# A change to a kernel

A Trainium2 kernel in Tile. Each change is traced through the code before it is run; then its result is given, and at the end why.

## The inputs

The reference program's inputs, by name, type and shape:

~~~text
x: float32 [4, 192, 128, 128]
L0_conv_w_qkv: float32 [768, 192, 1, 1]
L0_conv_w_dw: float32 [768, 1, 3, 3]
L0_conv_w_proj: float32 [192, 192, 1, 1]
L0_conv_w_fc1: float32 [12, 192, 1, 1]
L0_conv_b_fc1: float32 [12]
L0_conv_w_fc2: float32 [192, 12, 1, 1]
L0_conv_b_fc2: float32 [192]
L0_conv_temperature: float32 [8, 1, 1]
L1_conv_pos_w: float32 [192, 1, 3, 3]
L1_conv_pos_b: float32 [192]
L1_conv_qkv_w: float32 [576, 192]
L1_conv_proj_w: float32 [192, 192]
~~~

## The kernel

This version passes the check below. Parts that the changes do not touch are left out, as marked.

~~~python
from contextlib import ExitStack
import concourse.bass as bass
import concourse.tile as tile
from concourse import mybir
from concourse._compat import with_exitstack
F32 = mybir.dt.float32
BF16 = mybir.dt.bfloat16
AF = mybir.ActivationFunctionType
ALU = mybir.AluOpType
AX = mybir.AxisListType
B, C, H, W = 4, 192, 128, 128
HEADS0 = 8
CH0 = C // HEADS0
RED = 12
NPX = H * W
HALF = 96
G = 64
NG = 3
RB = 4
NB = H // RB
PX = RB * W
# ... lines 22 to 24 left out
NT = 9
HD1 = 32
NS = NG * NT * 4
GT = NT * 4
QR = 28
STRIP = 32
# ... lines 31 to 36 left out
    def add(self, engine, rank, cost, run, after=(), shape=None, latency=LATENCY):
        op = dict(engine=engine, rank=rank, cost=cost, run=run, shape=shape, latency=latency, seq=len(self.ops))
        op.update(after=list(after), first=[], users=[], issued=[])
# ... lines 40 to 45 left out
        for (_, bufs), held in self.pools.items():
# ... lines 47 to 59 left out
        for engine in ENGINES:
# ... lines 61 to 102 left out
        at = (p * H + r) % size
# ... lines 104 to 110 left out
def reached(n, dy):
    p, i = divmod(n, NB)
    rows = [i * RB + o + dy for o in range(RB)]
# ... lines 114 to 117 left out
    def tile(self, shape, dtype, tag, name):
        at = self.given * self.width % self.whole.shape[1]
        self.given += 1
        return self.whole[:, at : at + self.width]
class Stage:
    def __init__(self, ctx, tc, prefix, sbuf, psum, pools={}, change=(0.13, 0.05)):
        self.nc, self.bufs = tc.nc, {**sbuf, **psum}
        self.schedule, self.tiles, self.written, self.readers = Schedule(*change), {}, {}, {}
# ... lines 126 to 133 left out
    def tile(self, tag, key, shape=(128, PX), dtype=F32):
        t = self.tiles[key] = self.pools[tag].tile(list(shape), dtype, tag=tag, name="_".join(map(str, key)))
        return t
# ... lines 137 to 144 left out
    def repeat(self, ring, kind, m, n, size, rank=None):
        if n * RB % size:
            return
        run = lambda: self.nc.scalar.copy(ring[m][:, size : size + SPARE, :], ring[m][:, 0:SPARE, :])
        after = self.written[kind, m, n] + self.readers.get((kind, m, n - size // RB), [])
        rank = after[0]["rank"] + 0.01 if rank is None else rank
        self.written[kind, m, n].append(self.schedule.add("ACT", rank, 0.55, (run,), after))
# ... lines 152 to 158 left out
FULL, COLS, ROWS, QUADS, QUARTERS = "128x128", "128x64", "64x128", "128x32", "64x64"
HALVES = [slice(0, G), slice(G, 128)]
EXTRA = 2 * B * CH0 + B
# ... lines 162 to 217 left out
PLACES = {
# ... lines 219 to 274 left out
def channel_attention_then_dilated_attention(ctx: ExitStack, tc: tile.TileContext, d, out: bass.AP):
# ... lines 276 to 278 left out
    dram = ctx.enter_context(tc.tile_pool(name="dram", bufs=1, space=bass.MemoryType.DRAM))
    def load(pool, name):
        t = pool.tile(list(d[name].shape), d[name].dtype, tag=name, name=name)
        nc.sync.dma_start(t, d[name])
        return t
    mix1, mix2, biases = [], [], []
    for b in range(B):
        mix1.append(const.tile([128, C], F32, tag=f"mix1{b}", name=f"mix1{b}"))
        mix2.append(const.tile([128, C], F32, tag=f"mix2{b}", name=f"mix2{b}"))
    for p in range(B // 2):
        biases.append(const.tile([128, NG], F32, tag=f"bias{p}", name=f"bias{p}"))
    qk_dram = dram.tile([H, 2 * C, B, W], F32, tag="qk_dram", name="qk_dram")
# ... lines 291 to 298 left out
        sums = []
# ... lines 300 to 320 left out
def project(tc, x, load, other_loads, sums, qk_dram, v_dram, v2_dram):
    nc = tc.nc
    with ExitStack() as ctx:
        wts = ctx.enter_context(tc.tile_pool(name="p1w", bufs=1))
# ... lines 325 to 336 left out
def plan_projection(nc, stage, x, wx, wx2, dwv, vboth, ring, sums, qk_dram, v_dram, v2_dram):
    add, hold, tile_of, tiles = stage.schedule.add, stage.hold, stage.tile, stage.tiles
# ... lines 339 to 343 left out
    def loads(n):
        im0, rows = place(n)
# ... lines 346 to 361 left out
    def shared_pair(n):
        for e in range(2):
            to = tile_of("pu", ("pu", n + e, 3, 2))
            of = tiles["xs", n + 1] if e else tiles["xt", n][:, 2, :]
# ... lines 366 to 368 left out
    def shared_tile(n):
        for im in range(2):
            to = tiles["pu", n, 3, 2][HALVES[im]]
            mm(to, wx[:, 2 * C + 128 :], tiles["xt", n][:, im, :], start=False, stop=True)
    def qk_evict(n, mt, im):
        us = tiles.get(("us", n, mt)) or tile_of("us", ("us", n, mt), (128, RB, 2, W))
        nc.scalar.copy(us[:, :, im, :], rows3(tiles.pop(("pu", n, mt, im))))
    def qk_store(n, mt):
        im0, rows = place(n)
        nc.sync.dma_start(
            qk_dram[rows, mt * 128 : (mt + 1) * 128, im0 : im0 + 2, :].rearrange("h c b w -> c h (b w)"),
            tiles.pop(("us", n, mt)).rearrange("p h b w -> p h (b w)"),
        )
    def v_evict(n, m):
        at = n * RB % RING
        nc.scalar.copy(ring[m][:, at : at + RB, 1 : W + 1], rows3(tiles.pop(("pu", n, 3, m))))
    by_row = lambda a: a.rearrange("p r b w -> p (r b) w")
    def centre(n, shared):
        at = n * RB % RING
        if shared:
            to, of = rows3(tile_of("v2", ("v", n, True))), ring[2][:, at : at + RB, 1 : W + 1]
        else:
            to, of = tile_of("pa", ("pa", n), (128, RB, 2, W)), vboth[:, at : at + RB, :, 1 : W + 1]
            to, of = by_row(to), by_row(of)
        nc.scalar.activation(to, of, AF.Copy, scale=dwv[:, 2 if shared else 0, 4:5])
    def tap(n, t, last):
        acc = tiles["pa", n]
        to = tile_of("v", ("v", n, False), (128, RB, 2, W)) if last else acc
        for at, length, o in runs(n, t // 3 - 1, RING, False):
            nc.vector.scalar_tensor_tensor(
                by_row(to[:, o : o + length]),
# ... lines 400 to 405 left out
    def side(n, t):
        to = tile_of("side", ("side", n, t))
        for at, length, o in runs(n, t // 3 - 1, RING, False):
            nc.scalar.activation(
                rows3(to)[:, o : o + length, :],
# ... lines 411 to 414 left out
    def side_sum(n, t):
        v, z = rows3(tiles["v", n, True]), rows3(tiles.pop(("side", n, t)))
        reach = runs(n, t // 3 - 1, RING, False)
        rows = slice(reach[0][2], reach[-1][2] + reach[-1][1])
        nc.gpsimd.tensor_add(v[:, rows, :], v[:, rows, :], z[:, rows, :])
    def v_store(n, shared):
        im0, rows = place(n)
        t = tiles.pop(("v", n, shared))
        if not shared:
            by_channel = lambda a: a.rearrange("c h b w -> c (h b w)")
            nc.sync.dma_start(by_channel(v_dram[im0 // 2, :, rows]), by_channel(t))
            return
        for im in range(2):
            nc.sync.dma_start(flat(v2_dram[im0 + im, :, rows, :]), t[HALVES[im], :])
    def totals(n):
        p, i = divmod(n, NB)
        nc.vector.tensor_reduce(sums[p][0][:, :, i : i + 1], tiles["xt", n], AX.X, ALU.add)
    def edges(n, k):
# ... lines 433 to 437 left out
    def edge_row(n, to, of):
        nc.vector.tensor_reduce(sums[n // NB][2][:, :, to : to + 1], tiles["xt", n][:, :, of : of + W], AX.X, ALU.add)
    def at(name, n, k=0):
        first, step = PLACES1.get(name) or PLACES1[f"{name}_{n % 2}"]
        return n + first + step * k
    load_ops, pairs = {}, {}
    def plan_products(n):
        if n % 2 == 0:
            for m in (n, n + 1):
                load_ops[m] = add("SP", at("loads", m), 0.5, (loads, m), latency=6.0)
            two = [load_ops[n], load_ops[n + 1]]
            pairs[n] = pairs[n + 1] = add("PE", at("shared_pair", n), 0.86, (shared_pair, n), two, QUARTERS)
# ... lines 450 to 453 left out
        for mt in range(4):
            kind = "_v" if mt == 3 else mt
            first, second = (first_half_v, second_half_v) if mt == 3 else (first_half, second_half)
            args = (n,) if mt == 3 else (n, mt)
            a = add("PE", at(f"first_half{kind}", n), 1.72, (first, *args), [load_op], FULL)
# ... lines 459 to 465 left out
            hold("us", evs[0], add("SP", at(f"qkst{mt}", n), 0.3, (qk_store, n, mt), evs, latency=5.0))
            evs[1]["first"].append(evs[0])
        last = add("PE", at("shared1", n), 0.86, (shared_tile, n), [shared], COLS)
        users.append(last)
        for m in range(3):
            ev = add("ACT", at(f"vev{m}", n), 0.54, (v_evict, n, m), [last if m == 2 else b])
            stage.fill("u", m, n, RING, ev)
            stage.repeat(ring, "u", m, n, RING)
            hold("pu", shared if m == 2 else a, ev)
        users.append(add("DVE", at("totals", n), 1.65, (totals, n), [load_op]))
        users += [add("POOL", at("edges", n, k), 0.2, (edges, n, k), [load_op]) for k in range(3)]
# ... lines 477 to 481 left out
    def first_half_v(n):
        for im in range(2):
            pu = tile_of("pu", ("pu", n, 3, im))
            mm(pu, wx[:, 2 * C : 2 * C + 128], tiles["xt", n][:, im, :], start=True, stop=False)
    def second_half_v(n):
        for im in range(2):
            w = wx2[HALVES[im], 2 * C : 2 * C + 128]
            mm(tiles["pu", n, 3, im], w, tiles["xt", n][HALVES[im], 2, :], start=False, stop=True)
    def plan_conv(n):
        prev = first = add("ACT", at("centre0", n), 1.1, (centre, n, False), latency=0.3)
# ... lines 492 to 495 left out
        for m in range(2):
            stage.read("u", m, n, 0, first)
        hold("pa", first, prev)
        store = add("SP", at("vst0", n), 0.3, (v_store, n, False), [prev], latency=5.0)
        hold("v", prev, store)
        prev = first = add("ACT", at("centre1", n), 0.66, (centre, n, True))
        stage.read("u", 2, n, 0, first)
# ... lines 503 to 508 left out
        hold("v2", first, store)
# ... lines 510 to 514 left out
def gate_bias(nc, st, ps_g, p, xsum, xcol, xrow, wl, wl2, dwl, fc1T, bfc1, fc2T, bfc2, wprojI, wprojT, bias):
    if p == 0:
        nc.vector.tensor_add(wprojI, wprojI, wprojT)
    small = lambda shape, name: st.tile(shape, F32, tag=name, name=f"{name}{p}")
    sums = lambda name: ps_g.tile([128, SM], F32, tag="sm", name=name)
    tot = small([128, 3], "tot")
    nc.vector.reduce_sum(tot, xsum, axis=AX.X)
    col = small([128, 3, 2], "col")
    nc.vector.reduce_sum(col, xcol, axis=AX.X)
    reach = small([128, 3, 3, 3], "reach")
    cut = small([128, 3, 3, 2], "cut")
    nc.vector.tensor_sub(reach[:, :, :, 1], tot.unsqueeze(2).to_broadcast([128, 3, 3]), xrow)
    for e, c in enumerate((1, 0)):
        nc.vector.tensor_copy(cut[:, :, :, e], col[:, :, c : c + 1].to_broadcast([128, 3, 3]))
        nc.vector.tensor_sub(cut[:, :, 0, e], cut[:, :, 0, e], xcol[:, :, c, H - 1])
        nc.vector.tensor_sub(cut[:, :, 2, e], cut[:, :, 2, e], xcol[:, :, c, 0])
        nc.vector.tensor_sub(reach[:, :, :, 2 * e], reach[:, :, :, 1], cut[:, :, :, e])
    yield
    taps = lambda a: a.rearrange("p y x -> p (y x)")
    lt = small([HALF, 2, 2, NT], "lt")
    for im in range(2):
        half = slice(im * G, (im + 1) * G)
        pl = sums(f"pl{p}_{im}")[:HALF, : 2 * NT].rearrange("p (m t) -> p m t", m=2)
        for m in range(2):
            cols = slice(m * HALF, (m + 1) * HALF)
            nc.tensor.matmul(pl[:, m, :], wl[:, cols], taps(reach[:, im]), start=True, stop=False)
            nc.tensor.matmul(pl[:, m, :], wl2[half, cols], taps(reach[half, 2]), start=False, stop=True)
        nc.vector.tensor_mul(lt[:, :, im, :], pl, dwl)
    pool = small([HALF, 2, 2], "pool")
    nc.vector.reduce_sum(pool, lt, axis=AX.X)
    nc.vector.tensor_scalar_mul(pool, pool, 1.0 / NPX)
    yield
# ... lines 547 to 551 left out
    yield
    pf2 = sums(f"pf2{p}")[:HALF, :4].rearrange("p (m b) -> p m b", m=2)
    for m in range(2):
        nc.tensor.matmul(pf2[:, m, :], fc2T[:, m * HALF : (m + 1) * HALF], hid, start=True, stop=True)
    gate, sig = small([HALF, 2, 2], "gate"), small([HALF, 2, 2], "sig")
    nc.vector.tensor_add(gate, pf2, bfc2.unsqueeze(2).to_broadcast([HALF, 2, 2]))
    nc.scalar.activation(sig, gate, AF.Sigmoid)
    nc.vector.tensor_mul(gate, gate, sig)
    yield
    pb = sums(f"pb{p}")[:, :NG]
    for im in range(2):
        half = slice(im * G, (im + 1) * G)
        for to, cols in ((pb[:, im : im + 1], slice(0, 128)), (pb[half, 2:3], slice(128, C))):
            for s in range(2):
                nc.tensor.matmul(to, wprojI[:, s, cols], gate[:, s, im : im + 1], start=s == 0, stop=s == 1)
    nc.vector.tensor_copy(bias, pb)
def channel_attention(tc, d, load, qk_dram, mix1, mix2, band_p, u_p, gate_p, lent, gates):
    nc = tc.nc
    with ExitStack() as ctx:
        q_p = ctx.enter_context(tc.tile_pool(name="paq", bufs=1))
        k_p = ctx.enter_context(tc.tile_pool(name="pak", bufs=1))
        wts = ctx.enter_context(tc.tile_pool(name="paw", bufs=1))
        cut_p = ctx.enter_context(tc.tile_pool(name="pac", bufs=1))
        few_p = ctx.enter_context(tc.tile_pool(name="pax", bufs=2))
        st = ctx.enter_context(tc.tile_pool(name="pas", bufs=1))
        fin = ctx.enter_context(tc.tile_pool(name="paf", bufs=1))
        ps_c = ctx.enter_context(tc.tile_pool(name="papc", bufs=7, space=bass.MemoryType.PSUM))
        ps_s = ctx.enter_context(tc.tile_pool(name="paps", bufs=1, space=bass.MemoryType.PSUM))
        bands = [band_p.tile([128, 4, 2, 3, STRIP], F32, tag=f"band{k}", name=f"band{k}") for k in range(2)]
        for band in bands:
            nc.gpsimd.memset(band, 0.0)
        logits = fin.tile([CH0, B, 2, CH0], F32, tag="logits", name="logits")
        nq = fin.tile([CH0, B, 2], F32, tag="nq", name="nq")
        nk = fin.tile([CH0, B, 2, CH0], F32, tag="nk", name="nk")
        def shifted(dx):
            return slice(max(0, 1 - dx), min(W, W + 1 - dx)), slice(max(0, dx - 1), min(W, W + dx - 1))
        def loaded(hd, which, j):
            c0 = which * C + hd * CH0 + j
            few = few_p.tile([STRIP, 4, 2, 3, STRIP], F32, tag="few", name=f"few{which}_{hd}_{j}")
            nc.sync.dma_start(
                few.rearrange("p e c x m -> p e (c x m)"),
                d["bands"][:, which * C + hd * CH0 : which * C + (hd + 1) * CH0]
                .rearrange("p (e c) x m -> p e (c x m)", e=4)[:, :, j * 3 * STRIP : (j + 2) * 3 * STRIP],
            )
            turn = 3 * (2 * hd + which) + j // 2
            if turn % 3 == 0:
                u = lent.rearrange("p (e c w) -> p e c w", e=4, c=2)
            else:
                u = u_p.tile([128, 4, 2, B * W], F32, tag="u", name=f"u{which}_{hd}_{j}")
            for e in range(4):
                first = c0 + e * (CH0 // 4)
                for r in range(4):
                    to = (r + e) % 4 * STRIP
                    nc.sync.dma_start(
                        u[to : to + STRIP, e].rearrange("p c w -> p (c w)"),
                        qk_dram[r * STRIP : (r + 1) * STRIP, first : first + 2].rearrange("h c b w -> h (c b w)"),
                    )
            if hd and len(bands) == 2:
                for k in range(2):
                    bands.append(gate_p.tile([128, 4, 2, 3, STRIP], F32, tag="xcol", name=f"band{2 + k}"))
                    nc.gpsimd.memset(bands[-1], 0.0)
            band = bands[turn % len(bands)]
            for i in range(4):
                group = slice(i * STRIP, (i + 1) * STRIP)
                nc.gpsimd.tensor_copy(band[group, :, :, :, 1 : STRIP - 1], few[:, :, :, :, 1 : STRIP - 1])
                for e, m in ((i, 0), ((i + 1) % 4, STRIP - 1)):
                    nc.gpsimd.tensor_copy(band[group, e, :, :, m : m + 1], few[:, e, :, :, m : m + 1])
            return band, u
        def convolve(band, u, e, c, pc, dx):
            to, of = shifted(dx)
            for r in range(4):
                at = slice((r + e) % 4 * STRIP, (r + e) % 4 * STRIP + STRIP)
                nc.tensor.matmul(
                    pc[r * STRIP : (r + 1) * STRIP, :, to],
                    band[at, e, c, dx, :],
                    u[at, e, c, :].rearrange("p (b w) -> p b w", w=W)[:, :, of],
                    start=dx == 1,
# ... lines 629 to 635 stand in the diff
            flat = stats.rearrange("p b c s -> p (b c) s")
            sq = st.tile([128, B, CH0], F32, tag=f"sq{which}", name=f"sq{which}_{hd}")
            sqf = sq.rearrange("p b c -> p (b c)")
            nc.vector.tensor_mul(flat[:, :, 1:5:3], flat[:, :, 1:5:3], flat[:, :, 1:5:3])
            nc.vector.tensor_add(sqf, flat[:, :, 1], flat[:, :, 4])
            nc.vector.tensor_scalar_mul(sqf, sqf, float(W // 2))
            nc.vector.tensor_add(sqf, sqf, flat[:, :, 2])
# ... lines 643 to 703 stand in the diff
                        if b:
                            mixes.pop()
                    if (b, v) == (3, W // 8):
                        sums = ps_s.tile([128, SM], F32, tag="sm", name=f"sm{hd}")
                        extra = sums[:two, EXTRA:].rearrange("p (b c) -> p b c", b=B)
                        for im in range(B):
                            for edge, cut in enumerate(cuts):
# ... lines 711 to 735 stand in the diff
            )
            for b in range(B):
# ... lines 738 to 744 stand in the diff
            by_image = lambda a: a.rearrange("p (b c) -> p b c", b=B)
            nc.vector.tensor_copy(logits[:, :, hd % 2, :], by_image(sm[:, : B * CH0]))
            nc.vector.tensor_copy(nk[:, :, hd % 2, :], by_image(sm[:, B * CH0 : 2 * B * CH0]))
            nc.vector.tensor_copy(nq[:, :, hd % 2], sm[:, 2 * B * CH0 : EXTRA])
        def finish(hd):
            rows, norm_q, norm_k = logits[:, :, hd % 2, :], nq[:, :, hd % 2], nk[:, :, hd % 2, :]
            wide = lambda a: a.unsqueeze(2).to_broadcast([CH0, B, CH0])
            for a in (norm_q, norm_k):
                nc.scalar.activation(a, a, AF.Sqrt)
            yield
            for a in (norm_q, norm_k):
                nc.vector.tensor_scalar_max(a, a, 1e-12)
                nc.vector.reciprocal(a, a)
            nc.vector.tensor_mul(norm_q, norm_q, tempr[:, hd : hd + 1].to_broadcast([CH0, B]))
            nc.vector.tensor_mul(rows, rows, norm_k)
            nc.vector.tensor_mul(rows, rows, wide(norm_q))
            top, tot = (fin.tile([CH0, B], F32, tag=t, name=f"{t}{hd}") for t in ("top", "tot"))
            nc.vector.tensor_reduce(top, rows, AX.X, ALU.max)
            nc.vector.tensor_sub(rows, rows, wide(top))
            nc.scalar.activation(rows, rows, AF.Exp)
            yield
            nc.vector.reduce_sum(tot, rows, axis=AX.X)
# ... lines 767 to 780 stand in the diff
                        nc.scalar.dma_start(mix1[b + e][hd * CH0 : hd * CH0 + low], mixed[:low, e, :])
                    if low < CH0:
                        at = G + hd * CH0 + low - 128
                        nc.scalar.dma_start(mix2[b + e][at : at + CH0 - low], mixed[low:, e, :])
                yield
        pending, mixes = [gate(ps_s) for gate in gates], []
        def step():
            while pending:
                try:
                    return next(pending[0])
                except StopIteration:
                    pending.pop(0)
# ... lines 793 to 799 stand in the diff
            for _, n, dx in order:
                which, j, e = n // CH0, n % CH0 // 4, n % 4
                if dx == 1:
                    if n % 8 == 0:
# ... lines 804 to 810 stand in the diff
                    continue
                evicted(fulls[which], stats[which], e * (CH0 // 4) + j, pcs.pop(n))
                if n % 4 == 3:
                    step()
                if n % CH0 == CH0 - 1:
# ... lines 816 to 823 stand in the diff
                head(hd)
            while pending:
                step()
            for left in mixes:
                for _ in left:
                    pass
def second_pass(tc, x, w2, xv_p, mix1, mix2, biases, v_dram, v2_dram, out):
    nc = tc.nc
    with ExitStack() as ctx:
        pool = lambda name, bufs, **kw: ctx.enter_context(tc.tile_pool(name=name, bufs=bufs, **kw))
        stage = Stage(
            ctx,
            tc,
            "p2",
            dict(
                xv=XV, y=3, y2=3, prod=4, middle=2, side=1, moved=1, term=4, acc=4, o=3, s_sb=1, e=2, mx=2, sm=2, e_sb=2,
            ),
            dict(pc=2, ex=2, q=1, pa=1, sc=1),
            dict(xv=xv_p),
            (0.12, 1.6704),
        )
        add, hold, tile_of, tiles = stage.schedule.add, stage.hold, stage.tile, stage.tiles
        fill, read, repeat, written = stage.fill, stage.read, stage.repeat, stage.written
# ... lines 847 to 849 left out
        def ring_of(name, rows, width):
            return rings.tile([128, rows + SPARE, width], F32, tag=name, name=name)
# ... lines 852 to 857 left out
        def at(name, n, k=0):
            first, step = PLACES[name]
            return n + first + step * k
        mm = nc.tensor.matmul
        def loads(n, j, im):
            p, i = divmod(n, NB)
            rows = slice(i * RB, (i + 1) * RB)
            flat = lambda a: a.rearrange("c h w -> c (h w)")
            t = tile_of("xv", ("xv", n, j, im))
            if j < 2:
                of = v_dram[p, :, rows, im, :] if j else x[2 * p + im, 0:128, rows, :]
                nc.sync.dma_start(rows3(t), of)
                return
            for e, of in enumerate((x[2 * p + im, 128:C], v2_dram[2 * p + im])):
                nc.sync.dma_start(t[HALVES[e]], flat(of[:, rows, :]))
        def h_product(n, m, j):
            p = n // NB
            ps = tile_of("pc", ("ph", n, m)) if j == 0 else tiles["ph", n, m]
            for im in range(2):
# ... lines 877 to 879 left out
                to, cols = (ps, slice(0, 128)) if m < 2 else (ps[HALVES[im]], slice(128, C))
                mm(to, w[:, cols], tiles["xv", n, j, im], start=j == 0, stop=j == 2)
# ... lines 882 to 889 left out
        def plan_h(n):
# ... lines 891 to 894 left out
            used = [[[], []] for _ in range(3)]
            for m in range(3):
                us, shape = (0.86, FULL) if m < 2 else (0.96, COLS)
                ops = [add("PE", at(f"h_product{m}", n, j), us, (h_product, n, m, j), shape=shape) for j in range(3)]
# ... lines 899 to 906 left out
                repeat(hring, "h", m, n, RING)
                hold("pc", ops[0], ev)
# ... lines 909 to 912 left out
        def centre(n):
            at = n * RB % RING
            to, of = tile_of("pa", ("pa", n), (128, RB, 2, W)), hboth[:, at : at + RB, :, 1 : W + 1]
            nc.scalar.activation(
                by_row(to), by_row(of), AF.Identity, bias=posb[:, 0:1], scale=posw[:, 0, 4:5]
            )
        def tap(n, t, last):
            acc = tiles["pa", n]
            to = tile_of("y", ("y", n), (128, RB, 2, W)) if last else acc
            if last:
                for im in range(2):
                    tiles["y", n, im] = to[:, :, im, :]
            for at, length, o in runs(n, t // 3 - 1, RING, False):
                nc.vector.scalar_tensor_tensor(
                    by_row(to[:, o : o + length]),
# ... lines 928 to 933 left out
        def moved(n, k, t):
            to = tile_of("moved", ("moved", n), (128, 2, RB, 2, W)) if k == 0 else tiles["moved", n]
            for at, length, o in runs(n, t // 3 - 1, RING, False):
                nc.scalar.activation(
                    by_row(to[:, k, o : o + length]),
# ... lines 939 to 942 left out
        def moved_sum(n, k):
            reach = runs(n, MOVED[1 - k] // 3 - 1, RING, False)
            flat = lambda a: a[:, reach[0][2] : reach[-1][2] + reach[-1][1]].rearrange("p r b w -> p (r b w)")
            of = tiles["moved", n]
            nc.gpsimd.dma_start(flat(tiles["y", n] if k else of[:, 0]), flat(of[:, 1 - k]), accum_op=ALU.add)
        def side(n, ty, tx):
            key = ("side", n, ty)
            to = tile_of("middle" if ty == 1 else "side", key, (128, 3, PX)) if tx == 0 else tiles[key]
            for at, length, o in runs(n, ty - 1, RING, False):
                nc.scalar.activation(
                    rows3(to[:, tx, :])[:, o : o + length, :],
# ... lines 954 to 958 left out
        def side_rows(n, ty):
            reach = runs(n, ty - 1, RING, False)
            px = slice(reach[0][2] * W, (reach[-1][2] + reach[-1][1]) * W)
# ... lines 962 to 972 left out
        def summed_by_transfer(rank, us, run, after):
            issue = add("POOL", rank, 0.9, run, after)
            return add("DMA", rank + 0.01, us, (lambda: None,), [issue], latency=2.0)
        def plan_conv(n):
            prev = first = add("ACT", at("centre", n), 1.25, (centre, n), latency=0.3)
            for m in range(2):
                read("h", m, n, 0, first)
# ... lines 980 to 983 left out
            hold("pa", first, prev)
            two, mvs = prev, []
# ... lines 986 to 989 left out
            both = summed_by_transfer(at("moved_sum0", n), 4.0, (moved_sum, n, 0), mvs)
            both = summed_by_transfer(at("moved_sum1", n), 4.0, (moved_sum, n, 1), [both, two])
            hold("moved", mvs[0], both)
# ... lines 993 to 1005 left out
            return [sums[-2], two, both, [both, sums[-1]]]
        def kv_product(n, pair, j):
            w = wkv[:, pair, :]
            for im in range(2):
                key = ("pkv", n, pair, im)
                if j == 0:
                    mm(rows3(tile_of("pc", key)), w, tiles["y", n, im], start=True, stop=False)
                else:
                    half = HALVES[im]
                    mm(tiles[key], wkv2[half, pair, :], tiles["y", n, 2][half], start=False, stop=True)
# ... lines 1016 to 1019 left out
        def kv_evict(n, pair, im, e, kind, g):
            _, _, rows, pad = ring_rows(n, kind, g)
            nc.scalar.copy(rows[HALVES[im], :, pad : pad + W], rows3(tiles["pkv", n, pair, im])[HALVES[e]])
        def reflect(n, kind, g):
            _, _, rows, pad = ring_rows(n, kind, g)
            nc.scalar.copy(rows[:, :, 0:pad], rows[:, :, 2 * pad : pad : -1])
            nc.scalar.copy(rows[:, :, pad + W :], rows[:, :, pad + W - 2 : W - 2 : -1])
        PAIRS = ((("k", 0), ("k", 1)), (("v", 0), ("v", 1)), (("k", 2), ("v", 2)))
        def plan_kv(n, y):
            used = []
            for pair in (0, 1, 2):
# ... lines 1031 to 1041 left out
                for e, (kind, g) in enumerate(groups):
                    ring, size, _, _ = ring_rows(n, kind, g)
# ... lines 1044 to 1050 left out
        def windows(ring, size, n, g, t):
            dil = g + 1
            dy, dx = (t // 3 - 1) * dil, (t % 3) * dil
            for at, length, o in runs(n, dy, size, True):
                yield ring[g][:, at : at + length, dx : dx + W], slice(o * W, (o + length) * W)
        def query(n, g, j):
# ... lines 1057 to 1060 left out
            for im in range(2):
                mm(rows3(q[HALVES[im]]), wq1[:, g * G : (g + 1) * G], tiles["y", n, im], start=True, stop=False)
        def prod(n, g, ty):
            to = tile_of("prod", ("prod", n, g, ty), (128, 3, PX))
            for win, px in windows(kring, RING, n, g, 3 * ty):
                three = bass.AP(tensor=win.tensor, offset=win.offset, ap=[win.ap[0], [g + 1, 3], *win.ap[1:]])
                q = rows3(tiles["q", n, g][:, px])
                nc.vector.tensor_mul(
                    to[:, :, px].rearrange("p t (r w) -> p t r w", w=W),
                    q.unsqueeze(1).to_broadcast([128, 3, *q.shape[1:]]),
# ... lines 1071 to 1083 left out
        def plan_scores(n, y):
            prods, used, picks = [], [], []
            for g in range(NG):
# ... lines 1087 to 1089 left out
                mine = []
                for ty in range(3):
                    op = add("DVE", at(f"prod{g}", n, ty), 1.67, (prod, n, g, ty), [b])
                    read("k", g, n, (ty - 1) * (g + 1), op)
                    mine.append(op)
                hold("q", a, *mine)
                prods += mine
            for row in range(7):
                of = prods[4 * row // 3 : min(4 * row + 3, NG * NT - 1) // 3 + 1]
                op = add("PE", at(f"pick{row % 2 * (row < 6)}", n, row // 2), 0.86, (pick_sums, n, row), of, QUADS)
# ... lines 1100 to 1107 left out
        wide = lambda a: a.unsqueeze(2).to_broadcast([128, nh, NT, 4])
# ... lines 1109 to 1112 left out
        part = lambda n, s: parts[n % 2][:, :, :, s * GT : (s + 1) * GT].rearrange("p r g c -> p (r g) c")
        def evicted_scores(n):
            nc.scalar.copy(tile_of("s_sb", ("s_sb", n)), tiles.pop(("sc", n)))
        def by_pixel(n):
            s_sb = tiles.pop(("s_sb", n))
            st = tile_of("sc", ("st", n))[:, : RB * NS].rearrange("p (r c) -> p r c", c=NS)
            tiles["st", n] = st
            for r in range(RB):
                mm(st[:, r, :], s_sb[:, r * W : (r + 1) * W], order, start=True, stop=True)
        def top(n):
            nc.vector.tensor_reduce(tile_of("mx", ("mx", n), (128, nh, 4)), over(tiles["st", n]), AX.X, ALU.max)
        def below(n):
            e = tile_of("e", ("e", n), (128, RB, NS))
            nc.vector.tensor_sub(by_tap(e), by_tap(tiles.pop(("st", n))), wide(tiles.pop(("mx", n))))
        def exponential(n):
            nc.scalar.activation(tiles["e", n], tiles["e", n], AF.Exp, scale=HD1**-0.5)
        def total(n):
            sm = tile_of("sm", ("sm", n), (128, nh, 4))
            nc.vector.reduce_sum(sm, over(tiles["e", n]), axis=AX.X)
            nc.vector.reciprocal(sm, sm)
        def divide(n):
            e = tiles["e", n]
            nc.gpsimd.tensor_mul(by_tap(e), by_tap(e), wide(tiles.pop(("sm", n))))
        def part0(n):
            nc.scalar.copy(part(n, 0), whole(tiles["e", n]))
        def rest(n):
            e = whole(tiles["e", n])
            nc.gpsimd.tensor_sub(e, e, part(n, 0))
        def part1(n):
            nc.scalar.copy(part(n, 1), whole(tiles["e", n]))
        def part2(n):
            nc.gpsimd.tensor_sub(part(n, 2), whole(tiles.pop(("e", n))), part(n, 1))
# ... lines 1145 to 1147 left out
        def plan_softmax(n, picks):
            chain = [picks[-1]]
            def then(engine, us, run, shape=None):
                op = add(engine, at(run.__name__, n), us, (run, n), chain[-1:], shape)
# ... lines 1152 to 1155 left out
            st = then("PE", 0.9, by_pixel, FULL)
            hold("s_sb", s, st)
            mx = then("DVE", 0.57, top)
            lo = then("DVE", 0.55, below)
            hold("sc", st, lo)
            hold("mx", mx, lo)
            then("ACT", 0.55, exponential)
            sm = then("DVE", 1.35, total)
            dv = then("POOL", 0.95, divide)
            hold("sm", sm, dv)
# ... lines 1166 to 1177 left out
        def term(n, g, t):
            ex = tiles.pop(("ex", n, g, t))
            to = tile_of("term", ("term", n, g, t)) if t else tile_of("acc", ("acc", n, g))
            for win, px in windows(vring, RING_V, n, g, t):
                nc.vector.tensor_mul(rows3(to[:, px]), rows3(ex[:, px]), win)
        def term_sum(n, g, t):
            nc.gpsimd.tensor_add(tiles["acc", n, g], tiles["acc", n, g], tiles.pop(("term", n, g, t)))
        def out_product(n, m, g):
            if g == 0:
                for e in range(2 - m):
                    tile_of("pc", ("po", n, m, e))
# ... lines 1189 to 1195 left out
        def out_evict(n, m, e):
            nc.scalar.copy(tile_of("o", ("o", n, m, e)), tiles.pop(("po", n, m, e)))
        def store(n, m, e):
            p, i = divmod(n, NB)
            rows = slice(i * RB, (i + 1) * RB)
            o = tiles.pop(("o", n, m, e))
            if m == 0:
                nc.sync.dma_start(out[2 * p + e, 0:128, rows, :].rearrange("c h w -> c (h w)"), o)
                return
            for im in range(2):
                nc.sync.dma_start(out[2 * p + im, 128:C, rows, :].rearrange("c h w -> c (h w)"), o[HALVES[im], :])
        def plan_mixed(n, w):
            sums, spreads = [], []
            for g in range(NG):
                exs, prev = [], None
                for t in range(NT):
# ... lines 1212 to 1216 left out
                    if t == 0:
                        first = prev = tm
# ... lines 1219 to 1222 left out
                sums.append((first, prev))
            hold("e_sb", w, *spreads)
            used = []
            for m in range(2):
# ... lines 1227 to 1232 left out
                for e in range(2 - m):
                    ev = add("ACT", at(f"outev{m}", n, e), 0.58, (out_evict, n, m, e), ops[-1:])
                    hold("pc", ops[0], ev)
                    st = add("SP", at(f"store{m}", n, e), 0.3, (store, n, m, e), [ev], latency=5.0)
                    hold("o", ev, st)
            for g in range(NG):
                hold("acc", sums[g][0], *[op for op in used if op])
        ys = {}
        reads = {}
        for n in range(2 * NB + 2):
            if n < 2 * NB:
                plan_h(n)
            if 0 <= n - 1 < 2 * NB:
                b = n - 1
                ys[b] = plan_conv(b)
                reads[b] = plan_kv(b, ys[b])
            if n >= 2:
                b = n - 2
                used, picks = plan_scores(b, ys[b])
                first, two, _, _ = ys.pop(b)
                hold("y", two, *(reads[b] + used))
                hold("y2", first, *(reads.pop(b) + used))
                plan_mixed(b, plan_softmax(b, picks))
        stage.run(tc)
def _shapes_only():
# ... lines 1258 to 1263 stand in the diff
    for col in range(NS):
        order[col // 4 % 4 * 32 + col // 16 * 4 + col % 4, col] = 1
    spread = np.zeros((3, NT, 4, NT, 4, HD1), f)
    for t in range(NT):
        for h in range(4):
            spread[:, t, h, t, h] = 1
# ... lines 1270 to 1279 stand in the diff
        "pick": pick,
        "order": order,
        "spread": spread.reshape(NS, NT, 128).astype(bf),
    }
def _laid_out(inputs):
    import numpy as np
    a = {k: np.asarray(v) for k, v in inputs.items()}
    wq = a["L0_conv_w_qkv"][:, :, 0, 0]
    dw = a["L0_conv_w_dw"][:, 0].reshape(4 * C, NT)
    wproj = a["L0_conv_w_proj"][:, :, 0, 0]
    w1 = a["L1_conv_qkv_w"]
    def halves(w):
        return w.reshape(2, HALF, -1).transpose(1, 0, 2)
    def twice(w):
        g = w.reshape(NG, G, -1).transpose(1, 0, 2)
        return np.concatenate([g, g])
    def both(w):
        n = w.shape[1] // G
        z = np.zeros((2, G, n, 2, G), w.dtype)
        for im in range(2):
            z[im, :, :, im] = w.reshape(G, n, G)
        return z.reshape(128, n, 128)
    q1, k1, v1 = w1.T[:, :C], w1.T[:, C : 2 * C], w1.T[:, 2 * C :]
    kv1 = np.concatenate([k1[:, :128], v1[:, :128], k1[:, 128:], v1[:, 128:]], axis=1).reshape(C, 3, 128)
    def rest(w):
        return np.concatenate([w[128:], w[128:]])
    def by_tile(w):
# ... lines 1307 to 1326 stand in the diff
        "wprojT": halves(wproj.T),
        "fc1T": halves(a["L0_conv_w_fc1"][:, :, 0, 0].T),
        "bfc1": a["L0_conv_b_fc1"].reshape(RED, 1),
        "fc2T": a["L0_conv_w_fc2"][:, :, 0, 0].T,
        "bfc2": a["L0_conv_b_fc2"].reshape(2, HALF).T,
        "temp": np.broadcast_to(a["L0_conv_temperature"].reshape(1, HEADS0), (CH0, HEADS0)),
        "wph": wproj.T.reshape(HEADS0, CH0, C).transpose(1, 0, 2),
        "dwv": by_tile(dw[2 * C : 3 * C]),
        "wp1": wproj.T[:128],
        "wp2": wproj.T[128:],
        "posw": by_tile(a["L1_conv_pos_w"].reshape(C, NT)),
        "posb": by_tile(a["L1_conv_pos_b"].reshape(C, 1))[:, :, 0],
        "wq1": q1[:128],
        "wq2": both(q1[128:]),
        "wkv": kv1[:128],
        "wkv2": rest(kv1),
        "wo": twice(a["L1_conv_proj_w"].T)[:, :, :128],
        "wo2": np.stack([both(w) for w in a["L1_conv_proj_w"].T[:, 128:].reshape(NG, G, G)], axis=1)[:, :, 0],
        **_shapes_only(),
    }
    return {k: np.ascontiguousarray(v) for k, v in out.items()}
def build(arrays):
    import concourse.bacc as bacc
    nc = bacc.Bacc("TRN2", target_bir_lowering=False, num_devices=1, dynamic_dma_scratch_size=4096)
    d = {
        n: nc.dram_tensor(f"in_{n}", a.shape, mybir.dt.from_np(a.dtype), kind="ExternalInput").ap()
        for n, a in arrays.items()
    }
    out = nc.dram_tensor("out_0", (B, C, H, W), F32, kind="ExternalOutput").ap()
# ... lines 1356 to 1364 left out
~~~

## The check

Each version is built for the chip and then run in the instruction-level simulator with its race detector on. The run must end, and the outputs must be finite and agree with the reference within bounds. A version can fail by a data race, a semaphore race, a deadlock, NaN or inf, wrong values, a read of memory that it has not written, or a refusal by the build. The simulator fills memory that was never written with NaN and refuses most reads of bytes that still belong to an earlier tile. Tile gives a tile its slot at its first write; tiles of one tag take their slots in the order in which the code first writes them, while other ready work may be reordered; a deadlock over slots is found when the kernel is built.

## Change 1, to the kernel above

~~~diff
--- before.py
+++ after.py
@@ -629,7 +629,7 @@
                     stop=dx == 2,
                 )
         def evicted(full, stats, ch, pc):
-            nc.scalar.copy(full[:, :, :, ch, :], pc.rearrange("p b (v w) -> p b v w", w=4))
+            nc.scalar.copy(full[:, :, :, ch, :], pc.rearrange("p b (v w) -> p b v w", w=2))
             for b in range(B):
                 nc.vector.bn_stats(stats[:, b, ch, :], full[:, b, :, ch, :])
         def squares(hd, which, stats):
@@ -643,61 +643,66 @@
             nc.vector.tensor_add(sqf, sqf, flat[:, :, 5])
             return sq
         def cut_taps(hd):
-            both = []
+            taps = cut_p.tile([128, 2, 3, STRIP], F32, tag="taps", name=f"cuttaps{hd}")
+            nc.sync.dma_start(taps, d["cuttaps"][:, hd])
+            return taps
+        def cut_loaded(hd, edge, queue):
+            u = cut_p.tile([128, 2, B * W], F32, tag=f"u{edge % 2}", name=f"cut{hd}_{edge}")
+            first = (edge + 1) * STRIP - 2
             for which in range(2):
-                t = cut_p.tile([4 * CH0, 3, 2 * CH0], F32, tag=f"taps{which}", name=f"cuttaps{which}_{hd}")
-                nc.sync.dma_start(t, d["cuttaps"][:, which * HEADS0 + hd])
-                both.append(t)
-            return both
-        def cut_loaded(hd, edge, queue):
-            us = []
-            for which in range(2):
-                c0 = which * C + hd * CH0
-                u = cut_p.tile([4 * CH0, B * W], F32, tag=f"u{which}", name=f"cut{which}_{hd}_{edge}")
-                first = (edge + 1) * STRIP - 2
-                queue.dma_start(u, qk_dram[first : first + 4, c0 : c0 + CH0].rearrange("r c b w -> r c (b w)"))
-                us.append(u)
-            return us
-        def cut_convolved(hd, edge, us, taps):
-            pcut = ps_c.tile([128, B, W], F32, tag="pc", name=f"pcut{hd}_{edge}")
+                for h in range(2):
+                    c0 = which * C + hd * CH0 + h * (CH0 // 2)
+                    queue.dma_start(
+                        u[h * G : h * G + 2 * CH0, which],
+                        qk_dram[first : first + 4, c0 : c0 + CH0 // 2].rearrange("r c b w -> r c (b w)"),
+                    )
+            return u
+        def cut_convolved(hd, edges, us, taps):
+            pcut = {edge: ps_c.tile([128, B, W], F32, tag="pc", name=f"pcut{hd}_{edge}") for edge in edges}
             for dx in (1, 0, 2):
                 to, of = shifted(dx)
-                for which in range(2):
-                    nc.tensor.matmul(
-                        pcut[which * G : which * G + 2 * CH0, :, to],
-                        taps[which][:, dx, :],
-                        us[which].rearrange("p (b w) -> p b w", w=W)[:, :, of],
-                        start=dx == 1,
-                        stop=dx == 2,
-                    )
+                for edge in edges:
+                    for which in range(2):
+                        for h in range(2):
+                            rows = slice(h * G, h * G + 2 * CH0)
+                            at = (2 * which + (h + edge) % 2) * STRIP
+                            nc.tensor.matmul(
+                                pcut[edge][at : at + STRIP, :, to],
+                                taps[rows, which, dx, :],
+                                us[edge][rows, which].rearrange("p (b w) -> p b w", w=W)[:, :, of],
+                                start=dx == 1,
+                                stop=dx == 2,
+                            )
+            return pcut
+        def cut_kept(hd, edge, pcut):
             s_cut = cut_p.tile([128, B, W], F32, tag="s_cut", name=f"s_cut{hd}_{edge}")
-            if hd == 0 and edge == 0:
-                nc.gpsimd.memset(s_cut, 0.0)
-            for which in range(2):
-                rows = slice(which * G, which * G + 2 * CH0)
-                nc.scalar.copy(s_cut[rows], pcut[rows])
+            nc.scalar.copy(s_cut, pcut[edge])
             return s_cut
         def cut_turned(hd, edge, s_cut):
             turned = ps_c.tile([128, B, 128], F32, tag="pc", name=f"turned{hd}_{edge}")
             for b in range(B):
                 nc.tensor.transpose(turned[:, b, :], s_cut[:, b, :], ident)
             cut = cut_p.tile([128, B, 2, 2 * CH0], F32, tag=f"cut{edge}", name=f"cutT{hd}_{edge}")
-            nc.scalar.copy(cut, turned.rearrange("p b (k c) -> p b k c", k=2)[:, :, :, : 2 * CH0])
+            of = turned.rearrange("p b (k h c) -> p (b k) h c", k=2, h=2)[:, :, :, :CH0]
+            nc.scalar.copy(
+                cut.rearrange("p b k (h c) -> p (b k) h c", h=2), of[:, :, ::-1, :] if edge % 2 else of
+            )
             return cut
         def cut_squares(hd, edge, cut, sums):
             square = st.tile([128, B, 2, 2 * CH0], F32, tag="square", name=f"square{hd}_{edge}")
             nc.vector.tensor_mul(square, cut, cut)
             for which, sq in enumerate(sums):
                 for r in range(2):
-                    nc.vector.tensor_add(sq, sq, square[:, :, which, r * CH0 : (r + 1) * CH0])
+                    mine = square[:, :, which].rearrange("p b (h r c) -> p b h r c", h=2, r=2)[:, :, :, r, :]
+                    halves = sq.rearrange("p b (h c) -> p b h c", h=2)
+                    nc.vector.tensor_add(halves, halves, mine)
         def products(hd, q, sq, k, sk, us, taps):
-            gram = ps_c.tile([128, B, W], F32, tag="pc", name=f"gram{hd}")[:HALF, :, :HALF]
+            gram = ps_c.tile([128, B, W], F32, tag="pc", name=f"gram{hd}")[:, :, : 2 * CH0]
             cuts, two = [], 2 * CH0
+            pcut = cut_convolved(hd, (0, 1), us, taps)
+            us[2] = cut_loaded(hd, 2, nc.scalar)
+            s_cut = cut_kept(hd, 0, pcut)
             for b in range(B):
-                if b < 3:
-                    s_cut = cut_convolved(hd, b, us, taps)
-                    if b < 2:
-                        us = cut_loaded(hd, b + 1, nc.scalar)
                 for v in range(W // 4):
                     if v == W // 8 and b < 2 and mixes:
                         next(mixes[0], None)
@@ -711,25 +716,36 @@
                                 nc.tensor.matmul(
                                     extra[:, im, :], cut[:, im, 0], cut[:, im, 1], start=edge == 0, stop=edge == 2
                                 )
-                    four = lambda a: a[:, b, v].rearrange("p c w -> p (c w)")
-                    nc.tensor.matmul(gram[:, b, :], four(q), four(k), start=v == 0, stop=v == W // 4 - 1)
+                    for e in range(2):
+                        pair = lambda a: a[:, b, 2 * v + e].rearrange("p c w -> p (c w)")
+                        nc.tensor.matmul(
+                            gram[e * G : e * G + two, b, :], pair(q), pair(k), start=v == 0, stop=v == W // 4 - 1
+                        )
                 if b < 3:
                     cuts.append(cut_turned(hd, b, s_cut))
                     cut_squares(hd, b, cuts[b], (sq, sk))
+                if b == 0:
+                    pcut.update(cut_convolved(hd, (2,), us, taps))
+                if b < 2:
+                    s_cut = cut_kept(hd, b + 1, pcut)
             own = st.tile([two, B, CH0], F32, tag="own", name=f"own{hd}")
             other = st.tile([two, B, CH0], F32, tag="other", name=f"other{hd}")
             for r, to in enumerate((own, other)):
                 pick_row = same_row[:, r : r + 1].unsqueeze(1).to_broadcast([two, B, CH0])
-                nc.vector.tensor_mul(to, extra[:, :, r * CH0 : (r + 1) * CH0], pick_row)
+                mine = extra.rearrange("p b (h r c) -> p b h r c", h=2, r=2)[:, :, :, r, :]
+                by_half = lambda a: a.rearrange("p b (h c) -> p b h c", h=2)
+                nc.vector.tensor_mul(by_half(to), mine, by_half(pick_row))
             nc.vector.tensor_add(own, own, other)
-            kept = st.tile([128, B, CH0, 4], F32, tag="square", name=f"kept{hd}")[:HALF]
-            nc.vector.tensor_mul(
-                kept,
-                gram.rearrange("p b (c w) -> p b c w", w=4),
-                same.unsqueeze(1).unsqueeze(1).to_broadcast([HALF, B, CH0, 4]),
-            )
-            part = st.tile([HALF, B * CH0], F32, tag="part", name=f"part{hd}")
-            nc.vector.reduce_sum(part, kept.rearrange("p b c w -> p (b c) w"), axis=AX.X)
+            kept = st.tile([128, B, CH0, 2], F32, tag="kept", name=f"kept{hd}")
+            part = st.tile([128, B * CH0], F32, tag="part", name=f"part{hd}")
+            for e in range(2):
+                rows = slice(e * G, e * G + two)
+                nc.vector.tensor_mul(
+                    kept[rows],
+                    gram[rows].rearrange("p b (c w) -> p b c w", w=2),
+                    same[rows].unsqueeze(1).unsqueeze(1).to_broadcast([two, B, CH0, 2]),
+                )
+                nc.vector.reduce_sum(part[rows], kept[rows].rearrange("p b c w -> p (b c) w"), axis=AX.X)
             sm = sums[:CH0]
             nc.tensor.matmul(
                 sm[:, B * CH0 : 2 * B * CH0], ones[:, :CH0], sk.rearrange("p b c -> p (b c)"), start=True, stop=True
@@ -738,7 +754,9 @@
                 nc.tensor.matmul(
                     sm[:, 2 * B * CH0 + b : 2 * B * CH0 + b + 1], sq[:, b, :], ones[:, :1], start=True, stop=True
                 )
-            nc.tensor.matmul(sm[:, : B * CH0], fold, part, start=True, stop=False)
+            for e in range(2):
+                rows = slice(e * G, e * G + two)
+                nc.tensor.matmul(sm[:, : B * CH0], fold[rows], part[rows], start=e == 0, stop=False)
             nc.tensor.matmul(
                 sm[:, : B * CH0], fold_rows, own.rearrange("p b c -> p (b c)"), start=False, stop=True
             )
@@ -767,14 +785,18 @@
             nc.vector.reciprocal(tot, tot)
             nc.vector.tensor_mul(rows, rows, wide(tot))
             mixes.append(mix(hd))
+            next(mixes[-1])
         def mix(hd):
             low = min(max(128 - hd * CH0, 0), CH0)
+            wph = fin.tile([CH0, C], F32, tag="wph", name=f"wph{hd}")
+            nc.scalar.dma_start(wph, d["wph"][:, hd, :])
+            yield
             for b in range(0, B, 2):
                 mixed = fin.tile([CH0, 2, C], F32, tag="mixed", name=f"mixed{hd}_{b}")
                 pm = ps_s.tile([128, SM], F32, tag="sm", name=f"pm{hd}_{b}")
                 two = pm[:CH0, : 2 * C].rearrange("p (h o) -> p h o", h=2)
                 for e in range(2):
-                    nc.tensor.matmul(two[:, e, :], logits[:, b + e, hd % 2, :], wph[:, hd, :], start=True, stop=True)
+                    nc.tensor.matmul(two[:, e, :], logits[:, b + e, hd % 2, :], wph, start=True, stop=True)
                 nc.vector.tensor_copy(mixed, two)
                 for e in range(2):
                     if low:
@@ -793,7 +815,7 @@
         def head(hd):
             fulls, stats = [], []
             for which, pool in enumerate((q_p, k_p)):
-                fulls.append(pool.tile([128, B, W // 4, CH0, 4], F32, tag="conv", name=f"conv{which}_{hd}"))
+                fulls.append(pool.tile([128, B, W // 2, CH0, 2], F32, tag="conv", name=f"conv{which}_{hd}"))
                 stats.append(st.tile([128, B, CH0, 6], F32, tag=f"stats{which}", name=f"stats{which}_{hd}"))
             order = sorted((0.75 * n + k, n, dx) for n in range(2 * CH0) for k, dx in enumerate((1, 0, 2)))
             sources, pcs, sums = {}, {}, []
@@ -804,7 +826,7 @@
                         sources[n // 8] = loaded(hd, which, j)
                     if n == 40:
                         taps = cut_taps(hd)
-                        us = cut_loaded(hd, 0, nc.sync)
+                        us = {edge: cut_loaded(hd, edge, nc.sync) for edge in range(2)}
                     pcs[n] = ps_c.tile([128, B, W], F32, tag="pc", name=f"pc{hd}_{n}")
                 convolve(*sources[n // 8], e, j % 2, pcs[n], dx)
                 if dx != 2:
@@ -816,8 +838,8 @@
                     sums.append(squares(hd, which, stats[which]))
             products(hd, fulls[0], sums[0], fulls[1], sums[1], us, taps)
             pending.append(finish(hd))
-        same, same_row, fold, fold_rows, ones, ident, wph, tempr = (
-            load(wts, n) for n in "same same_row fold fold_rows ones ident wph temp".split()
+        same, same_row, fold, fold_rows, ones, ident, tempr = (
+            load(wts, n) for n in "same same_row fold fold_rows ones ident temp".split()
         )
         with tc.manual_schedule(engines={mybir.EngineType.PE}):
             for hd in range(HEADS0):
@@ -1258,6 +1280,8 @@
     import numpy as np
     f = np.float32
     eye = np.eye(C, dtype=f).reshape(2, HALF, C).transpose(1, 0, 2)
+    fold = np.zeros((2, G, CH0), f)
+    fold[:, : 2 * CH0] = np.repeat(np.eye(CH0, dtype=f), 2, axis=0)
     pick = np.zeros((128, QR + 32), f)
     pick[np.arange(128), QR + np.arange(128) // HD1] = 1
     order = np.zeros((128, NS), f)
@@ -1270,10 +1294,10 @@
     import ml_dtypes
     bf = ml_dtypes.bfloat16
     return {
-        "same": np.tile(np.eye(4, dtype=f), (CH0, 1)),
-        "same_row": np.repeat(np.eye(2, dtype=f), CH0, axis=0),
-        "fold": np.repeat(np.eye(CH0, dtype=f), 4, axis=0),
-        "fold_rows": np.tile(np.eye(CH0, dtype=f), (2, 1)),
+        "same": np.tile(np.eye(2, dtype=f), (G, 1)),
+        "same_row": np.tile(np.repeat(np.eye(2, dtype=f), CH0 // 2, axis=0), (2, 1)),
+        "fold": fold.reshape(128, CH0),
+        "fold_rows": np.concatenate([np.tile(h, (2, 1)) for h in np.split(np.eye(CH0, dtype=f), 2)]),
         "ones": np.ones((128, CH0), f),
         "ident": np.eye(128, dtype=f),
         "eye": eye,
@@ -1307,20 +1331,24 @@
         return np.stack([w[:128], w[:128], rest(w)], axis=1)
     bands = np.zeros((STRIP, 2 * C, 3, STRIP), dw.dtype)
     taps = dw[: 2 * C].reshape(2 * C, 3, 3)
-    cuttaps = np.zeros((4, CH0, 2 * HEADS0, 3, 2, CH0), dw.dtype)
+    cuttaps = np.zeros((2, 4, CH0 // 2, HEADS0, 2, 3, 2, CH0 // 2), dw.dtype)
+    by_head = taps.reshape(2, HEADS0, 2, CH0 // 2, 3, 3)
     for dy in range(3):
         o = np.arange(max(0, 1 - dy), min(STRIP, STRIP + 1 - dy))
         bands[o + dy - 1, :, :, o] = taps[:, dy, :]
         for r in range(2):
-            for c in range(CH0):
-                cuttaps[r + dy, c, :, :, r, c] = taps[c::CH0, dy, :]
+            for c in range(CH0 // 2):
+                for h in range(2):
+                    cuttaps[h, r + dy, c, :, :, :, r, c] = by_head[:, :, h, c, dy].transpose(1, 0, 2)
     wx = wq[: 3 * C].T
     out = {
         "x": a["x"],
         "wx": wx[:128],
         "wx2": rest(wx),
         "bands": bands,
-        "cuttaps": cuttaps.reshape(4 * CH0, 2 * HEADS0, 3, 2 * CH0),
+        "cuttaps": np.pad(
+            cuttaps.reshape(2, 2 * CH0, HEADS0, 2, 3, CH0), ((0, 0), (0, G - 2 * CH0), (0, 0), (0, 0), (0, 0), (0, STRIP - CH0))
+        ).reshape(128, HEADS0, 2, 3, STRIP),
         "wl": wq[3 * C :].T[:128],
         "wl2": rest(wq[3 * C :].T),
         "dwl": halves(dw[3 * C :]),
~~~

### Trace

1. The hunks in order.
- `evicted`: `w=4` becomes `w=2`.
- `cut_taps`: one tile `taps` [128,2,3,32].
- `cut_loaded`: tags `u0`/`u1` by edge parity, four DMAs into partitions 0:48 and 64:112.
- `cut_convolved`: several edges at once, four 32-partition outputs per `pc` tile, operands starting at partition 0 or 64.
- `cut_kept`: full copy; the memset is removed.
- `cut_turned`, `cut_squares`: regrouping by (h, r, c), reversed h for odd edges.
- `products`: `gram` [128,4,48]; the cut calls are reordered; two matmuls per v at partitions 0 and 64.
- `own`/`other`, `kept` (new tag), `part` in two halves.
- The fold matmul is split in two, on rows 0:48 and 64:112.
- `finish` calls `next(mixes[-1])`; `mix` loads `wph` per head.
- `fulls` becomes [128,4,64,24,2]; `us` becomes a dict; `wph` leaves `load`.
- Host: `fold`, `same`, `same_row`, `fold_rows`, `cuttaps` are relaid.

2. Cut loads. Edge 0 has `first` = 30 and edge 2 has 94, so rows 94..97 are in bounds. The source is 4 rows × 12 channels = 48 partitions, matching `h*G : h*G+48`. The matmul reads `us[edge][rows, which]` with the same rows, so partitions 48:64 and 112:128 are never read. `cuttaps` reshapes to (2,48,8,2,3,24) and pads to (2,64,8,2,3,32). Its partition is (r+dy)*12+c, the same as the data's r*12+c. The assigned block is (head, which, dx) = (8,2,3) on both sides.

3. Is `pcut` fully written before `nc.scalar.copy(s_cut, pcut[edge])`? `at` takes 0, 32, 64 and 96 over (which, h), each 32 wide. dx=1 comes first with `shifted(1)` = 0:128 and `start=True`. The padded tap columns give zeros in partitions 24:32 of each quadrant. All 128 partitions are written, so the removed memset is not needed. The Trainium skill, "PSUM — Partial Sum Buffer", says the first-matmul flag clears bits only in the quadrants written, so the four groups are independent.

4. Do row tiles collide in `pcut`? Within one dx and edge 0 the issue order is: (rows 0:48 → quadrant 0), (rows 64:112 → quadrant 1), (0:48 → quadrant 2), (64:112 → quadrant 3). These are different row tiles in one bank but in different quadrants. Each quadrant keeps its row tile over all three dx. The PSUM page's measured collision for two TensorE row tiles is one bank × quadrant. The vendor sentence it quotes is wider and names the bank alone. The passing `convolve` has rows `(r+e)%4` writing quadrant r of one tile, which is the same form. The risk here is present but not certain.

5. Layout after the turn. For an odd edge, h lands at quadrant 2*which+(h+1)%2, and `of[:, :, ::-1, :]` swaps it back. `cut` then holds (h, r, c12) in 48 columns. `cut_squares` picks r and adds into `sq` viewed as (h, c) = channel h*12+c, which is correct. `same_row` has row index (h, r, c) → eye[r]. `fold_rows` maps (h, r, c) → channel h*12+c. The `extra` groups are untouched and each `im` group closes before the next starts. The values agree.

6. Slots. `u0` holds edge 0, and `us[2]` takes `u0` again (bufs=1) after `cut_convolved(hd,(0,1))` has read it. That DMA on ACT waits for PE work that depends on sync-queue loads. `s_cut` (bufs=1) for edge 1 is written after `cut_turned(0)` reads the earlier one. For `pc` (bufs=7), the peak after b=0 is gram, pcut1, pcut2 and turned0, with pcut0 already released: at most five tiles. No slot cycle appears.

7. Gram. v runs 0..31 and `2*v+e` runs 0..63, covering W//2 = 64. `pair` is 24×2 = 48 columns. e=0 writes partitions 0:48 (quadrants 0, 1) and e=1 writes 64:112 (quadrants 2, 3). Both use the full 128 rows, so they are column tiles on disjoint quadrants. For b=1, `start` at v=0 clears bits after b=0's group has ended, and b=0's data stays. `kept[rows]` and `part[rows]` read only the written rows. `gram` is in PSUM and `same[rows]` starts on the same partition as the output. `same[p]` = eye[p%2] matches the w parity.

8. `squares`. `bn_stats` now streams (v64, w2), still 128 elements. Even and odd positions each count 64 = `W // 2`, so the sum of squares is unchanged.

9. `wph`. `finish(hd)` runs the first `next`, which issues the DMA into tag `wph` (bufs=1). Was `mix(hd-1)` done by then? `finish(hd-1)` is stepped during head hd. Its mix runs its two pairs at b=0 and b=1 of `products(hd)`, followed by `mixes.pop()`. `finish(hd)` is appended only after that. For the last head, `finish(6)` completes inside head 7, `finish(7)` runs in `while pending`, and the final loop drains it. In head 0 the gates use some of the 12 steps. The leftover steps and lines 704 to 706 keep the earlier order, and reads of `wph` precede the next write.

10. The fold matmuls:
`nc.tensor.matmul(sm[:, : B * CH0], fold[rows], part[rows], start=e == 0, stop=False)`.
- e=0: operands at partitions 0:48, output `sm` partitions 0:24, columns 0:96.
- e=1: operands at partitions 64:112, the same output.
- Then `fold_rows`, `own`: 48 partitions from 0, the same output again.

The Trainium skill, "TensorE: Matmul & The Clock Gate", says the row tile follows the operands' start partition and that matmuls in distinct row groups run concurrently. So these are three consecutive writes from row tiles 0, 64 and 0 into the same bank, the same quadrant 0 and the same 96 columns.

11. Does anything order them beyond queue order? The three lines are adjacent on PE. The e=1 matmul waits for the DVE `reduce_sum` of `part[64:112]`, which comes after that of `part[0:48]`. That is a wait on DVE, not on the completion of the e=0 matmul. The `fold_rows` matmul needs `own`, which DVE wrote earlier, so it follows e=1 at once from another row tile. The PSUM page leaves synchronising different row tiles on one bank to software and reports the collision error for this case at four or more columns. Before the change `fold` (96 rows from 0) and `fold_rows` (48 rows from 0) both started at partition 0. No printed line adds a wait.

12. A possible parallel in the passing code: `h_product` with m=2 writes `ps[HALVES[im]]`, and its weight lines are left out. `second_half_v` uses rows 0:64 and 64:128 but into separate tiles `("pu", n, 3, im)`. In `gate_bias`, a 128-row matmul is followed by `wl2[half]` in one region, and the full-row matmul overlaps the second's rows. None of these has disjoint row tiles on one quadrant.

13. Space. `wph` shrinks from 8×192×4 = 6144 to 768 bytes. `u0`/`u1` grow from 2048 to 4096 each, `kept` adds 768, and the taps shrink from 1152 to 768. The net change is about −900 bytes.

14. Weighing. Values, slots and written bytes trace clean. The fold accumulation in step 10 puts row tiles 0 and 64 on one bank and quadrant with only queue order between them, first at the end of `products(0)`, on every schedule. Step 4 is the weaker suspicion and would be of the same kind. The forecast is a PSUM bank conflict reported as a data race.

Verdict before the run: it fails with a data race (chance of passing: 33 in 100).

### Result

The version failed with a data race.

~~~text
PsumBankConflict: PSUM bank conflict (core 0): PE WRITE(sm0_7803) and the earlier PE WRITE(sm0_7803) both use PSUM bank 7, partitions 0-31, and nothing orders them: the earlier instruction is PE instruction #2218 and engine PE is only synchronized with PE instructions through #2212. PSUM collision: two Tensor Engine matmuls from different row tiles (stationary operands at SBUF partitions 0 and 64, tiling mode 64x32) write the same PSUM bank quadrant (partitions 0-23 and 0-23) without ordering. The PE array runs different row tiles of one tiling mode concurrently; on trn2 this is NRT error 1004 (PSUM_COLLISION) at 4 or more fp32 columns per matmul and silently wrong sums at 1-2 columns.
Prior Instruction I-7864 :  PE Matmult wait:S[DVE_49]>=843 out=[dt.float32@sm0_7803_set:[[388, 24], [1, 96]]] in=[dt.float32@part0_7854_set:[[96, 48], [1, 96]], dt.float32@fold_6292_set:[[24, 48], [1, 24]]] start_tensor_calc=True stop_tensor_calc=False tile_size=(64, 32) tile_position=(0, 0) 
Current Instruction I-7865 :  PE Matmult wait:S[DVE_49]>=844 out=[dt.float32@sm0_7803_set:[[388, 24], [1, 96]]] in=[dt.float32@part0_7854_set+6144:[[96, 48], [1, 96]], dt.float32@fold_6292_set+1536:[[24, 48], [1, 24]]] start_tensor_calc=False stop_tensor_calc=False tile_size=(64, 32) tile_position=(64, 0) 
~~~

## Trying a fix

Steps 10 and 11 found this fault. I-7864 is the `fold[rows]` matmul with e=0, row tile 0; I-7865 is e=1, row tile 64. Both write 96 columns of `sm0` on partitions 0-23, with nothing but queue order between them.

~~~diff
--- before.py
+++ after.py
@@ -739,4 +739,5 @@
             kept = st.tile([128, B, CH0, 2], F32, tag="kept", name=f"kept{hd}")
             part = st.tile([128, B * CH0], F32, tag="part", name=f"part{hd}")
+            nc.vector.memset(part, 0.0)
             for e in range(2):
                 rows = slice(e * G, e * G + two)
@@ -755,7 +756,5 @@
                     sm[:, 2 * B * CH0 + b : 2 * B * CH0 + b + 1], sq[:, b, :], ones[:, :1], start=True, stop=True
                 )
-            for e in range(2):
-                rows = slice(e * G, e * G + two)
-                nc.tensor.matmul(sm[:, : B * CH0], fold[rows], part[rows], start=e == 0, stop=False)
+            nc.tensor.matmul(sm[:, : B * CH0], fold, part, start=True, stop=False)
             nc.tensor.matmul(
                 sm[:, : B * CH0], fold_rows, own.rearrange("p b c -> p (b c)"), start=False, stop=True
~~~

One matmul over 128 rows replaces the two row tiles; the 48-row `fold_rows` matmul follows it from partition 0, the form that passed before the change. `fold` is zero on rows 48:64 and 112:128, and the memset makes `part` zero there, so no NaN enters. Tile orders the memset before both reductions. No space is added. The remaining risk is a later fault hidden behind this one, such as in the per-head `wph` slots or the cut layout, which trace clean. Chance of passing: 86 in 100.

The patched version passed the check.

The run confirms that the patched version passes the whole check, on the simulator only; no chip run was made. The patch cures the fault, since no fold operand starts at partition 64 any more. It gives up the two-matmul fold, so the product now waits for both reductions, and adds a clear of `part` for each head. The new layouts stay.

## Why change 1 failed

The Trainium skill, "PSUM — Partial Sum Buffer", gives the rule: two TensorE writes from different row tiles of one tiling mode into one bank × quadrant collide, and software must synchronise them. A chip would be harmed whenever the pair overlaps: error 1004 at four or more columns (not run). In the passing kernel the operands of both the `fold` and the `fold_rows` matmuls started at partition 0.

The trace in hindsight. The forecast before the first run was right. Steps 10 and 11 decided it. The message names their first pair; the further pair that step 11 stressed, e=1 against `fold_rows`, is not reported and goes with the repair.

Step 12's "None of these has disjoint row tiles on one quadrant" holds within each tile: `h_product` passes the whole 128-partition `xv` tile, `second_half_v` writes separate tiles, and in `gate_bias` the 128-row matmul overlaps `wl2[half, cols]`. Across tiles that take one slot in turn, such as the `pl` tiles of im=0 and im=1, rows 0:64 and 64:128 can meet on one bank, but the slot's release orders them. Step 9 leaned on left-out lines only for the number of steps that the gates take.

The patched version keeps `cut_convolved`, so step 4's doubt is settled for the checker, not for the chip.

To carry over. When two matmuls, such as the parts of a split contraction, have operands that start in different row tiles, check whether they write the same PSUM bank and quadrant. Queue order on TensorE does not separate different row tiles of one tiling mode.
